# A change to a kernel

A Trainium2 kernel in raw Bass. Each change is traced through the code before it is run; then its result is given, and at the end why.

## The inputs

From the reference program:

~~~python
kernel_name = 'mk_macaron_d1_jaxref_r8_d968ab'
_drawn_inputs = setup_inputs
def setup_inputs(seed: int=0):
    np.random.seed(seed)
    _w = jnp.asarray
    def _L0_attn_setup():
        import jax, jax.numpy as jnp
        import numpy as np
        D_MODEL = 128
        N_HEADS = 4
        N_KV_HEADS = 2
        HEAD_DIM = D_MODEL // N_HEADS
        N_REP = N_HEADS // N_KV_HEADS
        EPS_RMS = 1e-06
        EPS_NORM = 1e-12
        def _rmsnorm(x, w):
            var = jnp.mean(jnp.square(x), axis=-1, keepdims=True)
            return x * jax.lax.rsqrt(var + EPS_RMS) * w
        def _l2norm(x):
            n = jnp.sqrt(jnp.sum(jnp.square(x), axis=-1, keepdims=True))
            return x / jnp.maximum(n, EPS_NORM)
        key = jax.random.key(seed)
        ks = jax.random.split(key, 8)
        B, L = (2, 512)
        s = 0.02
        return {'x': jax.random.normal(ks[0], (B, L, D_MODEL), dtype=jnp.float32), 'norm_w': jnp.ones((D_MODEL,), dtype=jnp.float32), 'Wq': jax.random.normal(ks[1], (D_MODEL, N_HEADS * HEAD_DIM), dtype=jnp.float32) * s, 'Wk': jax.random.normal(ks[2], (D_MODEL, N_KV_HEADS * HEAD_DIM), dtype=jnp.float32) * s, 'Wv': jax.random.normal(ks[3], (D_MODEL, N_KV_HEADS * HEAD_DIM), dtype=jnp.float32) * s, 'Wo': jax.random.normal(ks[4], (N_HEADS * HEAD_DIM, D_MODEL), dtype=jnp.float32) * s, 'gate': jnp.asarray(0.1, dtype=jnp.float32), 'log_temperature': jnp.asarray(np.log(10.0), dtype=jnp.float32)}
    _L0_attn_in = _L0_attn_setup()
    def _L0_ffn_setup():
        import jax, jax.numpy as jnp
        import numpy as np
        DIM = 128
        HIDDEN = 384
        SCALE = 1.0 / 127.0
        def _dequant(w_int, dtype):
            return w_int.astype(dtype) * jnp.asarray(SCALE, dtype)
        key = jax.random.key(seed)
        k_x, k_g, k_u, k_d = jax.random.split(key, 4)
        x = jax.random.normal(k_x, (4, 256, DIM), dtype=jnp.float32)
        w_gate = jax.random.randint(k_g, (HIDDEN, DIM), -127, 128, dtype=jnp.int32)
        w_up = jax.random.randint(k_u, (HIDDEN, DIM), -127, 128, dtype=jnp.int32)
        w_down = jax.random.randint(k_d, (DIM, HIDDEN), -127, 128, dtype=jnp.int32)
        return {'x': x, 'w_gate': w_gate, 'w_up': w_up, 'w_down': w_down}
    _L0_ffn_in = _L0_ffn_setup()
    _d = {'L0_attn_x': _L0_attn_in['x'], 'L0_attn_norm_w': _L0_attn_in['norm_w'], 'L0_attn_Wq': _L0_attn_in['Wq'], 'L0_attn_Wk': _L0_attn_in['Wk'], 'L0_attn_Wv': _L0_attn_in['Wv'], 'L0_attn_Wo': _L0_attn_in['Wo'], 'L0_attn_gate': _L0_attn_in['gate'], 'L0_attn_log_temperature': _L0_attn_in['log_temperature'], 'L0_ffn_w_gate': _L0_ffn_in['w_gate'], 'L0_ffn_w_up': _L0_ffn_in['w_up'], 'L0_ffn_w_down': _L0_ffn_in['w_down']}
    _x0 = _d['L0_attn_x']
    _d['L0_attn_x'] = jax.random.normal(jax.random.fold_in(jax.random.key(seed), 1), (8, 1024, 128), dtype=_x0.dtype)
    del _x0
    return _d
def setup_inputs(seed=0):
    import zlib
    import numpy as np
    out = dict(_drawn_inputs(seed))
    spreads = {'L0_attn_norm_w': (1.0, 0.6)}
    factors = {'L0_attn_Wq': 64.0, 'L0_attn_Wk': 64.0, 'L0_attn_Wv': 64.0, 'L0_attn_Wo': 64.0}
    for name, (base, spread) in spreads.items():
        noise = np.random.default_rng([zlib.crc32(name.encode()), seed]).standard_normal(out[name].shape)
        drawn = base * np.exp(spread * noise) if base else spread * noise
        out[name] = jnp.asarray(drawn.astype(out[name].dtype))
    for name, factor in factors.items():
        out[name] = (out[name] * factor).astype(out[name].dtype)
    return out
~~~

## The kernel

This version passes the check below. Parts that the changes do not touch are left out, as marked.

~~~python
import concourse.bass as bass
from concourse import mybir
from contextlib import ExitStack
dt = mybir.dt
ALU = mybir.AluOpType
ACT = mybir.ActivationFunctionType
AXX = mybir.AxisListType.X
def macaron_kernel(nc, x, norm_w, wq, wk, wv, wo, gate, log_temp, w_gate, w_up, w_down, out):
    f32, f16, bf16, i32 = dt.float32, dt.float16, dt.bfloat16, dt.int32
    P = 128
    B, L, D = x.shape
    HID = w_gate.shape[0]
    NJ = HID // P
    DQ, DK = wq.shape[1], wk.shape[1]
    HD = 32
    NH, NKV = DQ // HD, DK // HD
    NQK = NH + NKV
    TPC = 4
    CH = TPC * P
    NT = B * L // P
    NC = NT // TPC
    TPB = L // P
    QCS = L // CH
# ... lines 24 to 30 left out
    with ctx:
        def sb(name, shape, d=f32):
            return ctx.enter_context(nc.sbuf_tensor(name, shape, d))
        def sem(name):
            return ctx.enter_context(nc.semaphore(name))
        X = sb("X", [P, NT, D])
        ident16 = sb("ident16", [P, P], f16)
        ident32 = sb("ident32", [P, P])
        causal = sb("causal", [P, P], bf16)
        ones32 = sb("ones32", [P, HD])
# ... lines 41 to 44 left out
        nhalf = sb("nhalf", [P, TPC * NQK])
        w_int = sb("w_int", [P, 3 * NJ, P], i32)
        w_flt = sb("w_flt", [P, 3 * NJ, P])
        w_nat = sb("w_nat", [P, 2, 3 * NJ, P], f16)
        WT = sb("WT", [P, 2, 3 * NJ, P], f16)
        qkvo = sb("qkvo", [P, DQ + 2 * DK + D])
        QKVO = sb("QKVO", [P, 2, DQ + 2 * DK + D], f16)
# ... lines 52 to 75 left out
        XT = [sb(f"XT{i}", [P, 2, CH], f16) for i in range(2)]
        NW = 1
        WD = sb("WD", [P, NW, P])
        SG = sb("SG", [P, NJ, CH])
        H = [sb(f"H{i}", [P, NJ, CH]) for i in range(2)]
        HH = [sb(f"HH{i}", [P, NJ - NW, CH], f16) for i in range(2)]
        HL = [sb(f"HL{i}", [P, NJ - NW, CH], f16) for i in range(2)]
        AMV = [sb(f"AMV{i}", [P, TPC, 2]) for i in range(2)]
        AN = [sb(f"AN{i}", [P, TPC, P]) for i in range(2)]
        AS = [sb(f"AS{i}", [P, 2, TPC, P], f16) for i in range(2)]
        rv = [sb(f"rv{i}", [P, TPC]) for i in range(2)]
        RMS = [sb(f"RMS{i}", [P, TPC]) for i in range(2)]
        A1 = [sb(f"A1{i}", [P, TPC]) for i in range(2)]
        B1 = [sb(f"B1{i}", [P, TPC]) for i in range(2)]
        SQ = sb("SQ", [P, TPC, NQK * HD])
# ... lines 91 to 99 stand in the diff
        RD = sb("RD", [P, CH])
        MX = sb("MX", [P, 2, TPC, NH])
        MN = sb("MN", [P, TPC, NH])
        bridge = sb("bridge", [P, 1])
        ON = sb("ON", [P, CH])
        OH = sb("OH", [P, CH], f16)
        OL = sb("OL", [P, CH], f16)
        ps = ctx.enter_context(nc.psum_tensor("ps", [P, 8, CH], f32))
        bank = [ps[:, 2 * i:2 * i + 2, :] for i in range(4)]
        G, U = ps[:, 0:NJ, :], ps[:, NJ:2 * NJ, :]
        XP = bank[3][:, 0, :]
        DN = bank[3][:, 1, :].rearrange("p (t d) -> p t d", t=TPC)
        SCORES = bank[0:2]
        PVD = bank[2][:, :, :]
        MB = [bank[3][:, i, :] for i in range(2)]
        w_bank = [bank[2][:, 0, :], bank[2][:, 1, :], bank[0][:, 1, :]]
        s_xin = [sem(f"s_xin{i}") for i in range(2)]
        (s_w, s_wo_in, s_one, s_wready, s_wprep, s_wt, s_wpe, s_kact, s_const) = [sem("s_" + n) for n in (
            "w", "wo_in", "one", "wready", "wprep", "wt", "wpe", "kact", "const")]
        (s_stat, s_rstd, s_xn, s_xp, s_xh, s_xl, s_gate, s_up, s_silu, s_h, s_hh, s_hl, s_dn,
         s_res, s_out, s_wd) = [sem("s_" + n) for n in (
            "stat", "rstd", "xn", "xp", "xh", "xl", "gate", "up", "silu", "h", "hh", "hl", "dn",
            "res", "out", "wd")]
        (a_stat, a_rstd, a_coef, a_xn, a_y, a_xh, a_xl, a_sq, a_ss, a_r, a_qn, a_hi, a_h2, a_lo, a_full,
# ... lines 124 to 129 stand in the diff
                step(i, i)
            with eng.Fori(0, (n - head - tail) // 2) as it:
                for u in range(2):
                    step(head + u, it * 2 + (head + u))
            for i in range(n - tail, n):
                step(i, i)
        def pipeline(eng, ops, early=(), after={}):
            lo, hi = min(o for o, _ in ops), max(o for o, _ in ops)
            first = 2 - lo
            first += (NC - hi - first) % 2
# ... lines 140 to 143 left out
            for i in range(-hi, first):
                step(i, i)
            with eng.Fori(0, (NC - hi - first) // 2) as it:
                for u in range(2):
                    step(first + u, it * 2 + (first + u))
# ... lines 149 to 152 left out
        def tiles(c):
            return X[:, bass.ds(c * TPC, TPC), :] if not isinstance(c, int) else \
                X[:, c * TPC:(c + 1) * TPC, :]
        def tile(c, t):
            if isinstance(c, int):
                return X[:, c * TPC + t, :]
            return X[:, bass.ds(c * TPC + t, 1), :].rearrange("p t d -> p (t d)")
        def ffn_dve(e, ph, when, after={}):
# ... lines 161 to 178 left out
            def x_lo(k, c):
                e.wait_ge(s_xh, c + NC * ph + 1)
                e.tensor_tensor(XT[k % 2][:, 1, :], XP, XT[k % 2][:, 0, :], ALU.subtract)\
                    .then_inc(s_xl, 1)
            def hidden(k, c):
# ... lines 184 to 188 left out
                e.scalar_tensor_tensor(H[k % 2][:, :, :], SG[:, :, :], k_isilu[:, 0:1], U,
                                       ALU.mult, ALU.mult).then_inc(s_h, 1)
            def residual(k, c):
                e.wait_ge(s_dn, c + NC * ph + 1)
                e.scalar_tensor_tensor(tiles(c), DN, k_ffn[:, 0:1], tiles(c),
                                       ALU.mult, ALU.add).then_inc(s_res, 1)
# ... lines 195 to 206 left out
        def ffn_pool(e, ph, when, after={}):
            def rstd(k, c):
# ... lines 209 to 214 left out
                e.tensor_tensor(NM[k % 2][:, :], MV[k % 2][:, :, 0], minus[:, :], ALU.mult)\
# ... lines 216 to 220 left out
                e.tensor_tensor(NB[k % 2][:, :], NM[k % 2][:, :], RS[k % 2][:, :], ALU.mult)\
                    .then_inc(s_rstd, 1)
            def h_lo(k, c):
                e.wait_ge(s_hh, c + NC * ph + 1)
                e.tensor_tensor(HL[k % 2][:, :, :], H[k % 2][:, NW:, :], HH[k % 2][:, :, :],
                                ALU.subtract).then_inc(s_hl, 1)
# ... lines 227 to 232 left out
        def ffn_act(e, ph, when, after={}):
# ... lines 234 to 242 left out
            def x_hi(k, c):
                g = c + NC * ph
                e.wait_ge(s_xp, g + 1)
                if k >= 2 or ph:
                    e.wait_ge(s_up, g - 1)
                e.activation(XT[k % 2][:, 0, :], XP, ACT.Copy).then_inc(s_xh, 1)
# ... lines 249 to 254 left out
            def h_hi(k, c):
                e.wait_ge(s_h, c + NC * ph + 1)
                e.activation(HH[k % 2][:, :, :], H[k % 2][:, NW:, :], ACT.Copy).then_inc(s_hh, 1)
# ... lines 258 to 262 left out
            pipeline(e, [(0, silu), (2, x_hi), (3, normalise), (0, h_hi)], early, after)
        def ffn_pe(e, ph, low, when=1):
# ... lines 265 to 272 left out
            def products(k, w, out):
                passes = [(0, 0), (0, 1)] + [(1, 0)] * low
                for j in range(NJ):
                    for a, (wp, xp) in enumerate(passes):
                        i = e.matmul(out[:, j, :], WT[:, wp, w * NJ + j, :], XT[k % 2][:, xp, :],
# ... lines 278 to 290 left out
            def down(k, c):
# ... lines 292 to 297 left out
                passes = [(hp, wp, j) for hp, wp in [(0, 0), (1, 0)] + [(0, 1)] * low
                          for j in range(NW, NJ)]
                for a, (hp, wp, j) in enumerate(passes):
                    for t in range(TPC):
                        e.matmul(DN[:, t, :],
                                 (HH, HL)[hp][k % 2][:, j - NW, t * P:(t + 1) * P],
# ... lines 304 to 306 left out
                    for t in range(TPC):
                        i = e.matmul(DN[:, t, :], H[k % 2][:, j, t * P:(t + 1) * P], WD[:, j, :],
                                     start=False, stop=j == NW - 1, skip_group_check=True)
                i.then_inc(s_dn, 1)
            early = [(x_t, 0)]
            if when == 0:
                x_t(0, 0)
                return
            pipeline(e, [(1, gate_), (-1, down), (1, up), (3, x_t)], early)
# ... lines 316 to 336 stand in the diff
                                and not (u == ("wo", 1) and k == 0)])
            seq = [(None, u) for u in planned(FIRST) + planned(LATE)] + \
                  [(k, u) for k in range(B) for g in range(NG) for u in uses_in(k, g)] + \
                  [(B, ("wo", 1))]
            reads = {a_cp: 0, a_free: 0}
            USE = {}
            for n, (k, u) in enumerate(seq):
                s = a_cp if u[0] == "qkv" else a_free
                reads[s] += 1
                USE[k, u] = (n, s, reads[s])
            in_batch = [u for g in range(NG) for u in uses_in(1, g)]
            PER = {a_cp: sum(u[0] == "qkv" for u in in_batch),
                   a_free: sum(u[0] != "qkv" for u in in_batch), a_full: len(in_batch)}
            def at_batch(s, k, b, v):
                return v if k is None or isinstance(b, int) else v + (b - k) * PER[s]
            def await_full(e, k, b, u):
                n = USE[k, u][0]
                e.wait_ge(a_full, at_batch(a_full, k, b, n + 1))
                return MB[n % 2]
            def await_read(e, k, b, u):
                n, s, v = USE[k, u]
                e.wait_ge(s, at_batch(s, k, b, v))
            return uses_in, await_full, await_read, seq, USE
        def width(g):
            qc, i = groups[g]
            return CH - max(0, i - TPC * qc) * P
        def att_pe(e, shift):
            uses_in, _, await_read, seq, USE = bank_uses(shift)
# ... lines 365 to 382 stand in the diff
                                      stop=True, skip_group_check=True)
                i_.then_inc(a_s, 1)
            def weigh(k, b, g):
                qc, i = groups[g]
                n = width(g)
                G = b * NG + g
                e.wait_ge(a_exp, 2 * G + 2)
                again = i == 0 and k * QCS + qc >= 1
                if again:
                    e.wait_ge(a_pvc, 2 * (b * QCS + qc) - 1)
                done = i >= TPC * qc
                for h in range(NH):
                    v0 = DQ + DK + HD * (h // 2)
                    e.matmul(PVD[HD * h:HD * h + HD, 0, CH - n:CH], V[k % 2][:, i, v0:v0 + HD],
                             PT[g % 2][:, h, 0:n], start=i == 0, stop=done, skip_group_check=True)
                if again:
                    e.wait_ge(a_pvc, 2 * (b * QCS + qc))
                for h in range(NH):
                    i_ = e.matmul(PVD[HD * h:HD * h + HD, 1, CH - n:CH], ones32[:, :],
                                  PT[g % 2][:, h, 0:n], start=i == 0, stop=done,
                                  skip_group_check=True)
                i_.then_inc(a_pv, 1)
            def use(k, b, u):
                rb = 0 if k is None else b + 1 if u[0] != "wo" else b - u[1]
                n = USE[k, u][0]
                q = n % 2
                if n >= 2:
                    pk, pu = seq[n - 2]
                    if k is None or isinstance(b, int):
# ... lines 412 to 454 stand in the diff
                else:
                    e.wait_ge(a_ol, rb * 2 + u[1] + 1)
                    for t in range(TPC):
                        for a, (o_, wp) in enumerate([(OH, 0), (OL, 0), (OH, 1)]):
# ... lines 459 to 465 stand in the diff
            scores(0, 0, 0, 0)
            scores(0, 0, 0, 1)
            def step(k, b):
                for g in range(NG):
                    if g + 1 < NG:
                        scores(k, b, g + 1, 0)
                        scores(k, b, g + 1, 1)
                    elif k + 1 < B:
                        scores(k + 1, b + 1, 0, 0)
# ... lines 475 to 481 left out
            drive(e, step, B, 1, 3)
            use(B, B, ("wo", 1))
            await_read(e, B, B, ("wo", 1))
        def att_act(e, shift, first=None):
            _, await_full, await_read, _, _ = bank_uses(shift)
            def exps(k, b, g):
                n = width(g)
                G = b * NG + g
                for hp in range(2):
                    e.wait_ge(a_s, 2 * G + hp + 1)
                    if hp == 0 and k * NG + g >= 2:
# ... lines 493 to 502 stand in the diff
                    src = await_full(e, k, b, ("qkv", half, c))
                    t0 = half * TPC + 2 * c
                    e.activation(V[kk % 2][:, t0:t0 + 2, :], src.rearrange("p (t n) -> p t n", t=2),
                                 ACT.Copy).then_inc(a_cp, 1)
                await_read(e, k, b, ("qkv", half, 1))
                t0 = half * TPC
                if not (isinstance(m, int) and m < 1):
                    e.wait_ge(a_ss, 2 * m - 1)
                e.activation(SQ[:, :, :], V[kk % 2][:, t0:t0 + TPC, 0:DQ + DK], ACT.Square)\
# ... lines 512 to 518 stand in the diff
            def pv_out(m, G, first=False):
                e.wait_ge(a_pv, G)
                if not first:
                    e.wait_ge(a_on, m)
# ... lines 523 to 529 stand in the diff
            stack_hi(0, 0)
            exps(0, 0, 0)
            stack_hi(1, 1)
            def step(k, b):
                m0 = 2 * (b + 1)
                for g in range(NG):
                    if g == 0 and k >= 1:
                        pv_out(b * 2 - 1, b * NG)
                    if g == G0:
                        pv_out(b * 2, b * NG + G0, k == 0)
                    if g + 1 < NG:
                        exps(k, b, g + 1)
                    elif k + 1 < B:
                        exps(k + 1, b + 1, 0)
                    if g == 2 and k >= 1:
                        o_hi(b * 2 - 1)
                    if g == 6:
                        o_hi(b * 2)
# ... lines 548 to 561 stand in the diff
            o_hi(B * 2 - 1)
        def att_pool(e, first=None):
            def rstds(m, half):
                e.wait_ge(a_stat, 2 * m + 2)
                if not (isinstance(m, int) and m < 2):
                    e.wait_ge(a_y, m - 1)
                e.tensor_tensor(rv[half][:, :], AMV[half][:, :, 1], eps_ln[:, :], ALU.add).then_inc(a_coef, 1)
                e.wait_ge(a_coef, 5 * m + 1)
                e.tensor_tensor(RMS[half][:, :], rv[half][:, :], eps_rms[:, :], ALU.mult).then_inc(a_coef, 1)
                e.wait_ge(a_coef, 5 * m + 2)
# ... lines 572 to 576 left out
                e.tensor_tensor(B1[half][:, :], rv[half][:, :], AMV[half][:, :, 0], ALU.mult).then_inc(a_coef, 1)
            def x_lo(m, half):
                e.wait_ge(a_xh, m + 1)
                e.tensor_tensor(AS[half][:, 1, :, :], AN[half][:, :, :], AS[half][:, 0, :, :],
                                ALU.subtract).then_inc(a_xl, 1)
            def norms(m, half):
                e.wait_ge(a_ss, 2 * m + 2)
                if not (isinstance(m, int) and m < 2):
                    e.wait_ge(a_qn, m - 1)
                e.tensor_tensor(R[half][:, :, :], SS[half][:, :, :],
                                nhalf[:, :].rearrange("p (t h) -> p t h", t=TPC), ALU.pow)\
# ... lines 588 to 597 stand in the diff
            if first is not None:
                {"rstds": rstds, "x_lo": x_lo}[first[0]](first[1], first[1])
                return
            norms(0, 0)
            stack_lo(0, 0)
            norms(1, 1)
            rstds(2, 0)
            stack_lo(1, 1)
            rstds(3, 1)
            x_lo(2, 0)
            x_lo(3, 1)
            def step(k, b):
                m0 = 2 * (b + 1)
                nxt = k + 1 < B
                if k >= 1:
                    o_lo(b * 2 - 1)
                if nxt:
                    norms(m0, 0)
                    norms(m0 + 1, 1)
                    stack_lo(m0, 0)
                o_lo(b * 2)
                if k + 2 < B:
                    rstds(m0 + 2, 0)
                if nxt:
                    stack_lo(m0 + 1, 1)
                if k + 2 < B:
                    rstds(m0 + 3, 1)
                    x_lo(m0 + 2, 0)
                    x_lo(m0 + 3, 1)
            drive(e, step, B, 1, 3)
            ffn_pool(e, 1, 0)
            o_lo(B * 2 - 1)
        def att_dve(e, shift, first=None):
            _, await_full, await_read, _, _ = bank_uses(shift)
            def stats(m, c, half):
                if not (isinstance(m, int) and m < 2):
                    e.wait_ge(a_coef, 5 * m - 5)
                if not (isinstance(m, int) and m < 1):
# ... lines 636 to 644 left out
            def normalise(m, c, half):
                e.wait_ge(a_rstd, m + 1)
                if not (isinstance(m, int) and m < 2):
                    e.wait_ge(a_xl, m - 1)
                for t in range(TPC):
                    i = e.tensor_scalar(AN[half][:, t, :], tile(c, t), AMV[half][:, t, 0:1],
                                        RMS[half][:, t:t + 1], ALU.subtract, ALU.mult)
                i.then_inc(a_xn, 1)
            def add_norm(m, c, half):
                e.wait_ge(a_coef, 5 * m + 5)
                e.wait_ge(a_xn, m + 1)
                for t in range(TPC):
# ... lines 657 to 666 stand in the diff
                    e.wait_ge(a_r, m - 1)
                e.tensor_reduce(SS[half][:, :, :], SQ[:, :, :].rearrange("p t (h d) -> p t h d", d=HD),
                                AXX, ALU.add).then_inc(a_ss, 1)
                e.wait_ge(a_ss, 2 * m + 1)
                e.tensor_scalar(SS[half][:, :, :], SS[half][:, :, :], 1.0 / (QSCALE * QSCALE), k_lim[:, 0:1],
                                ALU.mult, ALU.max).then_inc(a_ss, 1)
            def unit(kk, m, half):
                e.wait_ge(a_r, m + 1)
                if not (isinstance(m, int) and m < 2):
                    e.wait_ge(a_lo, m - 1)
                t0 = half * TPC
                e.tensor_tensor(
                    QN[half][:, :, :, :],
                    V[kk % 2][:, t0:t0 + TPC, 0:DQ + DK].rearrange("p t (h d) -> p t h d", d=HD),
                    R[half][:, :, :].unsqueeze(3).to_broadcast([P, TPC, NQK, HD]), ALU.mult)\
                    .then_inc(a_qn, 1)
# ... lines 683 to 703 stand in the diff
                await_read(e, k, b, ("m", half, NH - 1, TPC - 1, half))
# ... lines 705 to 718 stand in the diff
                    e.wait_ge(a_ol, m)
                e.reciprocal(RD[:, :], PVS[:, 1, :]).then_inc(a_rd, 1)
                e.wait_ge(a_rd, m + 1)
                e.tensor_tensor(ON[:, :], PVS[:, 0, :], RD[:, :], ALU.mult).then_inc(a_on, 1)
            def wo_out(k, b, u, c):
                src = await_full(e, k, b, u).rearrange("p (t d) -> p t d", t=TPC)
                e.scalar_tensor_tensor(tiles(c), src, k_wo[:, 0:1], tiles(c), ALU.mult, ALU.add)\
                    .then_inc(a_free, 1)
            if first is not None:
# ... lines 728 to 735 stand in the diff
            stats(3, 3, 1)
# ... lines 737 to 743 stand in the diff
                add_norm(2 + half, 2 + half, half)
# ... lines 745 to 753 stand in the diff
                    sums(m0, 0)
                    sums(m0 + 1, 1)
                if k >= 1:
                    wo_out(k, b, ("wo", 1), b * 2 - 1)
                if nxt:
                    unit(k + 1, m0, 0)
                o_norm(b * 2, k == 0)
                if nxt:
                    stack_hi2(m0, 0)
                    if k + 2 < B:
                        stats(m0 + 2, m0 + 2, 0)
                    unit(k + 1, m0 + 1, 1)
# ... lines 766 to 772 stand in the diff
                    ffn_dve(e, 1, 0)
                wo_out(k, b, ("wo", 0), b * 2)
# ... lines 775 to 781 stand in the diff
            drive(e, step, B, 1, 3)
            o_norm(B * 2 - 1)
            wo_out(B, B, ("wo", 1), B * 2 - 1)
        def by_heat(e, att):
            hot = e.value_load(hotflag[0:1, 0:1], min_val=0, max_val=1)
            with e.If(hot > 0):
# ... lines 788 to 793 stand in the diff
            e.dma_start(X[:, 0:TPC, :], xt[:, 0:TPC, :]).then_inc(s_xin[0], 16)
            e.dma_start(w_int[:, 0:NJ, :], w_gate.rearrange("(j p) d -> p j d", p=P)).then_inc(s_w, 16)
            e.dma_start(w_int[:, NJ:2 * NJ, :], w_up.rearrange("(j p) d -> p j d", p=P))\
                .then_inc(s_w, 16)
            e.dma_start(w_int[:, 2 * NJ:3 * NJ, :], w_down.rearrange("d (j p) -> d j p", p=P))\
                .then_inc(s_w, 16)
            e.dma_start(X[:, TPC:2 * TPC, :], xt[:, TPC:2 * TPC, :]).then_inc(s_xin[1], 16)
            for c in range(2, NC):
# ... lines 802 to 807 stand in the diff
                    .then_inc(s_out, 16)
            e.wait_ge(s_out, NC * 16)
        @block.gpsimd
        def _(e):
            e.memset(ident16[:, :], 0.0)
            e.memset(ident32[:, :], 0.0)
            e.memset(causal[:, :], 0.0)
            e.memset(ones32[:, :], 1.0)
            e.memset(nhalf[:, :], -0.5)
            e.memset(eps_ln[:, :], LN_EPS)
            e.memset(eps_rms[:, :], RMS_EPS)
            e.memset(one[:, :], 1.0)
            e.memset(minus[:, :], -1.0)
# ... lines 821 to 828 stand in the diff
            e.affine_select(out=causal[:, :], in_=causal[:, :], compare_op=ALU.is_ge, fill=MASKED,
                            base=0, pattern=[[1, P]], channel_multiplier=-1).then_inc(s_const, 1)
            ffn_pool(e, 0, 0)
            e.wait_ge(s_wt, 3)
            e.tensor_tensor(WD[:, :, :], WT[:, 0, 2 * NJ:2 * NJ + NW, :], WT[:, 1, 2 * NJ:2 * NJ + NW, :],
                            ALU.add).then_inc(s_wd, 1)
            ffn_pool(e, 0, 1, {NC - 3: lambda: att_pool(e, ("rstds", 0)),
                               NC - 2: lambda: att_pool(e, ("rstds", 1)),
                               NC - 1: lambda: [att_pool(e, ("x_lo", h)) for h in range(2)]})
            att_pool(e)
            ffn_pool(e, 1, 1)
        @block.scalar
        def _(e):
# ... lines 842 to 844 left out
            e.dma_start(qkvo[:, NQKV:], wo).then_inc(s_wo_in, 16)
# ... lines 846 to 852 left out
            for r in range(3):
                e.wait_ge(s_wpe, 3 + r)
                lo, hi = 8 * r, min(8 * r + 8, 6 * NJ)
                src = w_bank[r].bitcast(f16).rearrange("p (j n) -> p j n", n=P)
                e.activation(w16[:, lo:hi, :], src[:, 0:hi - lo, :], ACT.Copy).then_inc(s_wt, 1)
            e.wait_ge(s_wready, 1)
            ffn_act(e, 0, 1, {NC - 1: lambda: [att_act(e, False, ("x_hi", h)) for h in range(2)]})
            e.wait_ge(s_wready, 2)
            by_heat(e, att_act)
            ffn_act(e, 1, 1)
        @block.vector
        def _(e):
# ... lines 865 to 877 left out
            link(e.tensor_scalar(qkvo[:, 0:NQKV], qkvo[:, 0:NQKV], normw[:, 0:1], None, ALU.mult))
# ... lines 879 to 886 left out
            e.tensor_scalar(m4[:, 3:4], m4[:, 2:3], 2.0, None, ALU.mult).then_inc(s_wprep, 1)
# ... lines 888 to 890 left out
            link(e.tensor_scalar(ipw[:, :].bitcast(i32), pw[:, :].bitcast(i32), -1.0,
                                 float(0x7f000000), ALU.mult, ALU.add))
            link(e.tensor_scalar(w_flt[:, 0:2 * NJ, :], w_flt[:, 0:2 * NJ, :], ipw[:, 0:1], None,
                                 ALU.mult))
            link(e.tensor_scalar(w_flt[:, 2 * NJ:, :], w_flt[:, 2 * NJ:, :], ipw[:, 1:2], None,
                                 ALU.mult))
            link(e.tensor_copy(w_nat[:, 0, :, :], w_flt[:, :, :]))
            e.tensor_tensor(w_nat[:, 1, :, :], w_flt[:, :, :], w_nat[:, 0, :, :], ALU.subtract)\
# ... lines 899 to 902 left out
            link(e.tensor_scalar(k_silu[:, :], pw[:, 0:1], 1.0 / 127.0, None, ALU.mult))
            link(e.reciprocal(k_isilu[:, :], k_silu[:, :]))
            link(e.tensor_scalar(k_ffn[:, :], k_silu[:, :], k_silu[:, 0:1], 0.5 / 127.0, ALU.mult,
                                 ALU.mult))
            link(e.tensor_scalar(k_ffn[:, :], k_ffn[:, :], pw[:, 1:2], None, ALU.mult))
            e.wait_ge(s_wpe, 6)
            link(e.tensor_reduce(lo1[:, :], bank[1][0:1, 1, 0:P], AXX, ALU.max))
            e.tensor_scalar(loflag[:, :], lo1[:, :], 0.0, None, ALU.is_gt).then_inc(s_wready, 1)
            def attention_weights():
                link(e.tensor_scalar(qkvo[:, 0:NQKV], qkvo[:, 0:NQKV], ipw[:, 2:3], None, ALU.mult))
                link(e.tensor_scalar(qkvo[:, NQKV:], qkvo[:, NQKV:], ipw[:, 3:4], None, ALU.mult))
                link(e.tensor_copy(QKVO[:, 0, :], qkvo[:, :]))
                link(e.tensor_tensor(QKVO[:, 1, :], qkvo[:, :], QKVO[:, 0, :], ALU.subtract))
                link(e.tensor_scalar(k_lim[:, :], ipw[:, 2:3], ipw[:, 2:3], None, ALU.mult))
                link(e.tensor_scalar(k_lim[:, :], k_lim[:, :], (L2_MIN / QSCALE) ** 2, 1e-37, ALU.mult,
                                     ALU.max))
                link(e.tensor_scalar(k_wo[:, :], gate_t[:, :], pw[:, 2:3], pw[:, 3:4], ALU.mult, ALU.mult))
                e.wait_ge(s_kact, 1)
                link(e.tensor_scalar(hotflag[:, :], k_exp[0:1, 0:1], HOT, None, ALU.is_gt))
                e.tensor_scalar(k_exp[:, :], k_exp[:, :], 1.0 / (QSCALE * QSCALE), None, ALU.mult)\
                    .then_inc(s_wready, 1)
# ... lines 924 to 929 left out
            by_heat(e, att_dve)
            ffn_dve(e, 1, 1)
        @block.tensor
        def _(e):
# ... lines 934 to 942 left out
            for r in range(3):
                dst = w_bank[r].bitcast(f16)
                for a, (s, j) in enumerate(blocks[8 * r:8 * r + 8]):
                    i = e.transpose(dst[:, a * P:(a + 1) * P], w_nat[:, s, j, :], ident16[:, :])
# ... lines 947 to 952 left out
            e.wait_ge(s_wready, 1)
# ... lines 954 to 961 left out
            e.wait_ge(s_wready, 2)
            by_heat(e, att_pe)
# ... lines 964 to 985 left out
~~~

## The check

Each version is built for the chip and then run in the instruction-level simulator with its race detector on. The run must end, and the outputs must be finite and agree with the reference within bounds. A version can fail by a data race, a semaphore race, a deadlock, NaN or inf, wrong values, a read of memory that it has not written, or a refusal by the build. The simulator fills memory that was never written with NaN and refuses most reads of bytes that still belong to an earlier tile.

## Change 1, to the kernel above

~~~diff
--- before.py
+++ after.py
@@ -91,9 +91,8 @@
         SS = [sb(f"SS{i}", [P, TPC, NQK]) for i in range(2)]
         R = [sb(f"R{i}", [P, TPC, NQK]) for i in range(2)]
         QN = [sb(f"QN{i}", [P, TPC, NQK, HD]) for i in range(2)]
-        ST = [sb(f"ST{i}", [P, TPC, NQK, 4, HD], f16) for i in range(2)]
-        QT = [sb(f"QT{i}", [P, NH, L], f16) for i in range(2)]
-        KT = [sb(f"KT{i}", [P, NKV, L], f16) for i in range(2)]
+        ST = [sb(f"ST{i}", [P, NQK, TPC, 4, HD], f16) for i in range(2)]
+        QKT = [sb(f"QKT{i}", [P, QCS, NQK, CH], f16) for i in range(2)]
         V = [sb(f"V{i}", [P, TPB, NQKV]) for i in range(2)]
         PT = [sb(f"PT{i}", [P, NH, CH]) for i in range(2)]
         PVS = sb("PVS", [P, 2, CH])
@@ -124,6 +123,7 @@
          a_free, a_cp, a_s, a_exp, a_pv, a_pvc, a_rd, a_on, a_oh, a_ol, a_mx) = [sem("a_" + n) for n in (
             "stat", "rstd", "coef", "xn", "y", "xh", "xl", "sq", "ss", "r", "qn", "hi", "h2", "lo",
             "full", "free", "cp", "s", "exp", "pv", "pvc", "rd", "on", "oh", "ol", "mx")]
+        d_x, d_t, d_u = [[sem(f"{n}{i}") for i in range(2)] for n in ("d_x", "d_t", "d_u")]
         block = ctx.enter_context(nc.Block())
         def drive(eng, step, n, head, tail):
             for i in range(head):
@@ -316,21 +316,18 @@
         groups = [(qc, i) for qc in range(QCS) for i in range(TPC * (qc + 1))]
         NG = len(groups)
         G0 = TPC
-        USES = {0: [("x", 0), ("x", 1)], 1: [("qkv", 0, 0), ("qkv", 0, 1)],
-                2: [("qkv", 1, 0), ("qkv", 1, 1)], 3: [("wo", 1)],
-                7: [("t", 0, 0), ("t", 0, 1)], 8: [("t", 0, 2), ("wo", 0)],
-                10: [("t", 1, 0), ("t", 1, 1)], 11: [("t", 1, 2)]}
-        MOVED = {0: [], 1: [], 2: USES[0], 3: USES[1], 4: USES[2]}
-        FIRST = [("x", 0), ("x", 1)] + [("qkv", h, c) for h in range(2) for c in range(2)] + \
-                [("t", 0, j) for j in range(3)]
-        LATE = [("t", 1, j) for j in range(3)]
+        USES = {1: [("qkv", 0, 0), ("qkv", 0, 1)], 2: [("qkv", 1, 0), ("qkv", 1, 1)],
+                3: [("wo", 1)], 8: [("rows", 0), ("wo", 0)], 11: [("rows", 1)]}
+        MOVED = {1: [], 2: [], 3: USES[1], 4: USES[2]}
+        FIRST = [("qkv", h, c) for h in range(2) for c in range(2)] + [("rows", 0)]
+        LATE = [("rows", 1)]
         def row_uses(half):
             return [("m", half, h, t, kb) for h in range(NH) for t in range(TPC)
-                    for kb in range(half + 1)] + [("u", half, j) for j in range(2)]
+                    for kb in range(half + 1)]
         def bank_uses(shift):
             def planned(us):
                 return [v for u in us
-                        for v in [u] + (row_uses(u[1]) if shift and u[0] == "t" and u[2] == 2 else [])]
+                        for v in ([u] if u[0] != "rows" else row_uses(u[1]) if shift else [])]
             def uses_in(k, g):
                 us = MOVED.get(g, USES.get(g, [])) if k == 0 else USES.get(g, [])
                 return planned([u for u in us if not (u[0] != "wo" and k == B - 1)
@@ -365,18 +362,16 @@
             def scores(k, b, g, hp):
                 qc, i = groups[g]
                 n = width(g)
-                q0 = (qc + 1) * CH - n
                 G = b * NG + g
                 if k * NG + g >= 1:
                     e.wait_ge(a_exp, 2 * G + hp - 1)
                 if hp == 0 and i == 0:
-                    u = ("u", qc, 1) if shift else ("t", qc, 2)
-                    await_read(e, *((k - 1, b - 1) if k else (None, None)), u)
+                    e.wait_ge((d_u if shift else d_t)[qc], b * 16 + 16)
                 diag = i >= TPC * qc
                 for h in range(2):
                     o = SCORES[hp][:, h, 0:n]
-                    i_ = e.matmul(o, KT[k % 2][:, hp, i * P:(i + 1) * P],
-                                  QT[k % 2][:, 2 * hp + h, q0:q0 + n], start=True, stop=True)
+                    i_ = e.matmul(o, QKT[k % 2][:, i // TPC, NH + hp, i % TPC * P:(i % TPC + 1) * P],
+                                  QKT[k % 2][:, qc, 2 * hp + h, CH - n:CH], start=True, stop=True)
                 if diag:
                     for h in range(2):
                         i_ = e.matmul(SCORES[hp][:, h, 0:P], ident16[:, :], causal[:, :], start=False,
@@ -412,43 +407,23 @@
                         await_read(e, pk, pk, pu)
                     else:
                         await_read(e, pk, b + (pk - k), pu)
-                m16 = MB[q].bitcast(f16)
-                if u[0] == "x":
+                if u[0] == "qkv":
                     half = u[1]
-                    e.wait_ge(a_xl, rb * 2 + half + 1)
-                    for part in range(2):
-                        for t in range(TPC):
-                            i_ = e.transpose(m16[:, (part * TPC + t) * P:(part * TPC + t + 1) * P],
-                                             AS[half][:, part, t, :], ident16[:, :])
-                elif u[0] == "qkv":
-                    half = u[1]
-                    await_read(e, k, b, ("x", half))
+                    e.wait_ge(d_x[half], rb * 16 + 16)
                     for t in range(2):
                         tt = 2 * u[2] + t
                         for a, (xp, wp) in enumerate([(0, 0), (1, 0), (0, 1)]):
                             i_ = e.matmul(MB[q][:, t * NQKV:(t + 1) * NQKV],
                                           XT[half][:, xp, tt * P:(tt + 1) * P],
                                           QKVO[:, wp, 0:NQKV], start=a == 0, stop=a == 2)
-                elif u[0] in "tu":
-                    if u[0] == "t":
-                        e.wait_ge(a_lo, rb * 2 + u[1] + 1)
-                        e.wait_ge(a_h2, rb * 2 + u[1] + 1)
-                    else:
-                        e.wait_ge(a_mx, (rb * 2 + u[1] + 1) * 3)
-                    for h in range(2):
-                        for t in range(TPC):
-                            i_ = e.transpose(
-                                m16[:, (h * TPC + t) * P:(h * TPC + t + 1) * P],
-                                ST[u[1]][:, t, 2 * u[2] + h, :, :].rearrange("p s d -> p (s d)"),
-                                ident16[:, :])
                 elif u[0] == "m":
                     half, h, t, kb = u[1:]
                     if (h, t, kb) == (0, 0, 0):
-                        await_read(e, k, b, ("t", half, 2))
+                        e.wait_ge(d_t[half], rb * 16 + 16)
                     kp = 0 if k is None else (k + 1) % 2
                     n_ = CH if kb < half else (t + 1) * P
-                    i_ = e.matmul(MB[q][:, 0:n_], QT[kp][:, h, half * CH + t * P:half * CH + t * P + P],
-                                  KT[kp][:, h // 2, kb * CH:kb * CH + n_], start=True, stop=True)
+                    i_ = e.matmul(MB[q][:, 0:n_], QKT[kp][:, half, h, t * P:(t + 1) * P],
+                                  QKT[kp][:, kb, NH + h // 2, 0:n_], start=True, stop=True)
                     if kb == half:
                         i_ = e.matmul(MB[q][:, t * P:(t + 1) * P], causal[:, :], ident16[:, :],
                                       start=False, stop=True, skip_group_check=True)
@@ -459,7 +434,7 @@
                             i_ = e.matmul(MB[q][:, t * P:(t + 1) * P], o_[:, t * P:(t + 1) * P],
                                           QKVO[:, wp, NQKV:], start=a == 0, stop=a == 2)
                 i_.then_inc(a_full, 1)
-            first = [u for k, u in seq if k is None and u[:2] not in (("t", 1), ("m", 1), ("u", 1))]
+            first = [u for k, u in seq if k is None and u[:2] != ("m", 1)]
             late = [u for k, u in seq if k is None and u not in first]
             for u in first:
                 use(None, None, u)
@@ -493,10 +468,10 @@
                         e.wait_ge(a_pv, G - 1)
                     e.activation(PT[g % 2][:, 2 * hp:2 * hp + 2, 0:n], SCORES[hp][:, :, 0:n], ACT.Exp,
                                  scale=k_exp[:, 0:1]).then_inc(a_exp, 1)
-            def x_hi(m, half, k, b):
+            def x_hi(m, half):
                 e.wait_ge(a_xn, m + 1)
                 if m is not half:
-                    await_full(e, k, b, ("x", half))
+                    e.wait_ge(d_x[half], (m - half) * 8)
                 e.activation(AS[half][:, 0, :, :], AN[half][:, :, :], ACT.Copy).then_inc(a_xh, 1)
             def qkv_out(kk, m, k, b, half):
                 for c in range(2):
@@ -512,7 +487,10 @@
                     .then_inc(a_sq, 1)
             def stack_hi(m, half):
                 e.wait_ge(a_qn, m + 1)
-                e.activation(ST[half][:, :, :, 0, :], QN[half][:, :, :, :], ACT.Copy).then_inc(a_hi, 1)
+                if not (isinstance(m, int) and m < 2):
+                    e.wait_ge((d_u if shift else d_t)[half], (m - half) * 8)
+                e.activation(ST[half][:, :, :, 0, :].rearrange("p h t d -> p t h d"),
+                             QN[half][:, :, :, :], ACT.Copy).then_inc(a_hi, 1)
             def o_hi(m):
                 e.wait_ge(a_on, m + 1)
                 e.activation(OH[:, :], ON[:, :], ACT.Copy).then_inc(a_oh, 1)
@@ -523,7 +501,7 @@
                 for i in range(2):
                     e.activation(PVS[:, i, :], PVD[:, i, :], ACT.Copy).then_inc(a_pvc, 1)
             if first is not None:
-                x_hi(first[1], first[1], None, None)
+                x_hi(first[1], first[1])
                 return
             for half in range(2):
                 qkv_out(0, half, None, None, half)
@@ -548,14 +526,14 @@
                     if k + 1 < B:
                         if k == 0 and g == 1:
                             for half in range(2):
-                                x_hi(2 + half, half, None, None)
+                                x_hi(2 + half, half)
                         g_ = g - 2 if k == 0 else g
                         if g_ in (1, 2):
                             qkv_out(k + 1, m0 + (g_ == 2), k, b, int(g_ == 2))
                         if g in (5, 7):
                             stack_hi(m0 + (g == 7), int(g == 7))
                     if k + 2 < B and g in (9, 10):
-                        x_hi(m0 + 2 + (g == 10), int(g == 10), k, b)
+                        x_hi(m0 + 2 + (g == 10), int(g == 10))
             drive(e, step, B, 1, 3)
             pv_out(B * 2 - 1, B * NG)
             ffn_act(e, 1, 0)
@@ -588,10 +566,11 @@
                     .then_inc(a_r, 1)
             def stack_lo(m, half):
                 e.wait_ge(a_hi, m + 1)
-                e.tensor_tensor(ST[half][:, :, 0:NH, 2, :], QN[half][:, :, 0:NH, :],
-                                ST[half][:, :, 0:NH, 0, :], ALU.subtract)
-                e.tensor_tensor(ST[half][:, :, NH:NQK, 1, :], QN[half][:, :, NH:NQK, :],
-                                ST[half][:, :, NH:NQK, 0, :], ALU.subtract).then_inc(a_lo, 1)
+                qn = QN[half].rearrange("p t h d -> p h t d")
+                e.tensor_tensor(ST[half][:, 0:NH, :, 2, :], qn[:, 0:NH, :, :],
+                                ST[half][:, 0:NH, :, 0, :], ALU.subtract)
+                e.tensor_tensor(ST[half][:, NH:NQK, :, 1, :], qn[:, NH:NQK, :, :],
+                                ST[half][:, NH:NQK, :, 0, :], ALU.subtract).then_inc(a_lo, 1)
             def o_lo(m):
                 e.wait_ge(a_oh, m + 1)
                 e.tensor_tensor(OL[:, :], ON[:, :], OH[:, :], ALU.subtract).then_inc(a_ol, 1)
@@ -657,10 +636,6 @@
                     i = e.tensor_scalar(tile(c, t), tile(c, t), A1[half][:, t:t + 1], B1[half][:, t:t + 1],
                                         ALU.mult, ALU.subtract)
                 i.then_inc(a_y, 1)
-            def xt_out(k, b, half):
-                src = await_full(e, k, b, ("x", half))
-                e.tensor_copy(XT[half][:, :, :], src.bitcast(f16).rearrange("p (s n) -> p s n", s=2))\
-                    .then_inc(a_free, 1)
             def sums(m, half):
                 e.wait_ge(a_sq, m + 1)
                 if not (isinstance(m, int) and m < 2):
@@ -683,21 +658,13 @@
             def stack_hi2(m, half):
                 e.wait_ge(a_hi, m + 1)
                 if shift:
-                    e.memset(ST[half][:, :, 0:NH, 3, 0:2], 0.0)
-                e.tensor_copy(ST[half][:, :, 0:NH, 1, :], ST[half][:, :, 0:NH, 0, :])
-                e.tensor_copy(ST[half][:, :, NH:NQK, 2, :], ST[half][:, :, NH:NQK, 0, :]).then_inc(a_h2, 1)
-            def t_out(kk, k, b, half, j, u="t"):
-                src = await_full(e, k, b, (u, half, j)).bitcast(f16)
-                src = src.rearrange("p (h n) -> p h n", h=2)
-                cols = slice(half * CH, half * CH + CH)
-                dst = QT[kk % 2][:, 2 * j:2 * j + 2, cols] if j < 2 else KT[kk % 2][:, :, cols]
-                e.tensor_copy(dst, src).then_inc(a_free, 1)
-            def transposed(kk, m, k, b, half):
-                for j in range(3):
-                    t_out(kk, k, b, half, j)
+                    e.memset(ST[half][:, 0:NH, :, 3, 0:2], 0.0)
+                e.tensor_copy(ST[half][:, 0:NH, :, 1, :], ST[half][:, 0:NH, :, 0, :])
+                e.tensor_copy(ST[half][:, NH:NQK, :, 2, :], ST[half][:, NH:NQK, :, 0, :]).then_inc(a_h2, 1)
+            def rows(m, k, b, half):
                 if not shift:
                     return
-                for _, h, t, kb in [u[1:] for u in row_uses(half) if u[0] == "m"]:
+                for _, h, t, kb in [u[1:] for u in row_uses(half)]:
                     src = await_full(e, k, b, ("m", half, h, t, kb))
                     e.tensor_reduce(MX[:, kb, t, h:h + 1], src[:, 0:CH if kb < half else (t + 1) * P],
                                     AXX, ALU.max).then_inc(a_free, 1)
@@ -705,14 +672,11 @@
                 e.tensor_tensor(MN[:, :, :], MX[:, 0, :, :], MX[:, half, :, :], ALU.max)\
                     .then_inc(a_mx, 1)
                 e.wait_ge(a_mx, 3 * m + 1)
-                e.tensor_scalar(ST[half][:, :, 0:NH, 3, 0], MN[:, :, :], -1.0, None, ALU.mult)\
+                st = [ST[half][:, 0:NH, :, 3, i].rearrange("p h t -> p t h") for i in range(2)]
+                e.tensor_scalar(st[0], MN[:, :, :], -1.0, None, ALU.mult).then_inc(a_mx, 1)
+                e.wait_ge(a_mx, 3 * m + 2)
+                e.scalar_tensor_tensor(st[1], MN[:, :, :], -1.0, st[0], ALU.mult, ALU.subtract)\
                     .then_inc(a_mx, 1)
-                e.wait_ge(a_mx, 3 * m + 2)
-                e.scalar_tensor_tensor(ST[half][:, :, 0:NH, 3, 1], MN[:, :, :], -1.0,
-                                       ST[half][:, :, 0:NH, 3, 0], ALU.mult, ALU.subtract)\
-                    .then_inc(a_mx, 1)
-                for j in range(2):
-                    t_out(kk, k, b, half, j, "u")
             def o_norm(m, first=False):
                 e.wait_ge(a_pvc, 2 * m + 2)
                 if not first:
@@ -728,8 +692,6 @@
                 {"stats": stats, "normalise": normalise, "add_norm": add_norm}[first[0]](
                     first[1], first[1], first[1])
                 return
-            for half in range(2):
-                xt_out(None, None, half)
             sums(0, 0)
             sums(1, 1)
             stats(2, 2, 0)
@@ -737,7 +699,7 @@
             for half in range(2):
                 unit(0, half, half)
                 stack_hi2(half, half)
-                transposed(0, half, None, None, half)
+                rows(half, None, None, half)
             for half in range(2):
                 normalise(2 + half, 2 + half, half)
             for half in range(2):
@@ -745,9 +707,6 @@
             def step(k, b):
                 m0 = (b + 1) * 2
                 nxt = k + 1 < B
-                if nxt:
-                    xt_out(k, b, 0)
-                    xt_out(k, b, 1)
                 if k >= 1:
                     o_norm(b * 2 - 1)
                 if nxt:
@@ -766,7 +725,7 @@
                     if k + 2 < B:
                         stats(m0 + 3, m0 + 3, 1)
                     stack_hi2(m0 + 1, 1)
-                    transposed(k + 1, m0, k, b, 0)
+                    rows(m0, k, b, 0)
                     if k + 2 < B:
                         normalise(m0 + 2, m0 + 2, 0)
                 if not nxt:
@@ -775,7 +734,7 @@
                 if k + 2 < B:
                     normalise(m0 + 3, m0 + 3, 1)
                 if nxt:
-                    transposed(k + 1, m0 + 1, k, b, 1)
+                    rows(m0 + 1, k, b, 1)
                 if k + 2 < B:
                     add_norm(m0 + 2, m0 + 2, 0)
                     add_norm(m0 + 3, m0 + 3, 1)
@@ -788,6 +747,35 @@
                 att(e, True)
             with e.Else():
                 att(e, False)
+        def turn(e, shift):
+            def x(m):
+                e.wait_ge(a_xl, m + 1)
+                if m >= 2:
+                    e.wait_ge(a_cp, 2 * m - 2)
+                e.dma_start(XT[m % 2].rearrange("p s (t n) -> p (s t) n", n=P),
+                            AS[m % 2].rearrange("p s t n -> p (s t) n"), transpose=True)\
+                    .then_inc(d_x[m % 2], 16)
+            def stack(m, heads, done):
+                e.dma_start(QKT[m // QCS % 2][:, m % 2, 0:heads, :].rearrange("p h (t n) -> p (h t) n", n=P),
+                            ST[m % 2][:, 0:heads, :, :, :].rearrange("p h t s d -> p (h t) (s d)"),
+                            transpose=True).then_inc(done, 16)
+            def qk(m):
+                e.wait_ge(a_lo, m + 1)
+                e.wait_ge(a_h2, m + 1)
+                if m // QCS >= 2:
+                    e.wait_ge(a_exp, (m // QCS - 1) * 2 * NG)
+                stack(m, NQK, d_t[m % 2])
+                if shift:
+                    e.wait_ge(a_mx, 3 * m + 3)
+                    stack(m, NH, d_u[m % 2])
+            x(0)
+            x(1)
+            for k in range(B):
+                for half in range(2):
+                    qk(2 * k + half)
+                for half in range(2):
+                    if k + 1 < B:
+                        x(2 * k + 2 + half)
         on_all = [[0, P], [1, 1]]
         @block.sync
         def _(e):
@@ -802,6 +790,8 @@
                 e.wait_ge(s_xin[c % 2], (c // 2) * 16)
                 e.dma_start(X[:, c * TPC:(c + 1) * TPC, :], xt[:, c * TPC:(c + 1) * TPC, :])\
                     .then_inc(s_xin[c % 2], 16)
+            e.wait_ge(s_wready, 2)
+            by_heat(e, turn)
             for c in range(NC):
                 e.wait_ge(s_res, NC + c + 1)
                 e.dma_start(ot[:, c * TPC:(c + 1) * TPC, :], X[:, c * TPC:(c + 1) * TPC, :])\
@@ -821,8 +811,8 @@
             e.memset(ST[0][:, :, :, 3, :], 0.0)
             e.memset(ST[1][:, :, :, 3, :], 0.0).then_inc(s_const, 1)
             e.wait_ge(s_const, 1)
-            e.memset(ST[0][:, :, NH:NQK, 3, 0:2], 1.0)
-            e.memset(ST[1][:, :, NH:NQK, 3, 0:2], 1.0)
+            e.memset(ST[0][:, NH:NQK, :, 3, 0:2], 1.0)
+            e.memset(ST[1][:, NH:NQK, :, 3, 0:2], 1.0)
             for m in (ident16, ident32):
                 e.affine_select(out=m[:, :], in_=m[:, :], compare_op=ALU.not_equal, fill=1.0, base=0,
                                 pattern=[[-1, P]], channel_multiplier=1)
~~~

### Trace

1. Hunks in order.
 - ST is relaid as [P, NQK, TPC, 4, HD]; QT and KT merge into QKT [P, QCS, NQK, CH].
 - Six semaphores are added: d_x, d_t, d_u, two each.
 - USES, MOVED, FIRST, LATE and row_uses lose the "x", "t" and "u" uses of MB.
 - `scores` waits d_t/d_u and reads QKT.
 - PE `use` drops its transposes; qkv waits d_x, "m" waits d_t.
 - ACT `x_hi` and `stack_hi` wait on DMA semaphores.
 - Pool `stack_lo`, DVE `stack_hi2` and the MN writes follow the new ST.
 - xt_out and t_out go; `transposed` becomes `rows`.
 - SP gets `turn`, with DMA transposes, under by_heat.
 - The memsets of ST are reindexed.

2. Sizes: B=8, QCS=2, NQK=6, NG=12, NC=16. QKT holds 2·6·512·2 = 12288 B each; QT+KT held 8192+4096 = 12288. ST keeps 6144 B. Space is unchanged.

3. DMA legality. The source ST view is [128, 24, 128] f16 and the destination is [128, 24, 128]; the x form is [128, 8, 128]. The dtype is 2-byte, 128 partitions is a multiple of 16, the destination is SBUF and SP is HWDGE, as the Trainium skill's DMA page requires for a transpose. That page also warns that two transposing streams corrupt each other: all the printed transposes issue from SP, so there is one stream. Read blockwise, dst[(s d), h, t·128+p] = ST[p,h,t,(s d)], which is what the old PE transpose and copy put in QT/KT. The builder's treatment of the middle dimension is not printed.

4. Addresses. `scores` reads K at QKT[.., i//4, NH+hp, (i%4)·128..] and Q at [qc, 2hp+h, CH-n:CH]. Old q0=(qc+1)·CH-n is the same column within half qc. For qc=1, i=5: n=384, Q columns 128..511, K half 1 block 1. Correct. "m" likewise: kb<half reads 512 columns, else (t+1)·128. The `rearrange` views in stack_hi, stack_lo and st[] pair p,t,h,d consistently and keep at most three free dims, as stack_lo had before.

5. XT and AS. x(m) waits a_xl ≥ m+1, then m≥2 waits a_cp ≥ 2m-2. For m=2: a_cp ≥ 2, both bank reads of m=0, each after the PE matmuls that read XT[0]. PE waits `rb*16+16`: rb=0 gives 16, rb=1 gives 32. x_hi(m) waits (m-half)·8: m=2 gives 16, m=15 gives 112, which is seven transposes on d_x[1], the last being m=13. AS is then free. The next increment needs that x_hi, so no wait can be met by another DMA's partial counts.
 Does x(0) overwrite XT[0] while the phase-0 FFN still reads it? Pool's x_lo needs a_xh from ACT's hook at NC-1. ACT's own ops end with h_hi(15), which needs s_h from `hidden`, which follows the up product. The body that places the hook in the step is left out; the hook at the last ACT index fits that order.

6. ST and QKT. qk(m) waits a_lo and a_h2 ≥ m+1, so slots 0,1,2 are written; slot 3 is Pool's memset, before stack_lo on the same queue. stack_hi(m≥2) waits 16·(m//2), so the last DMA has read ST. `stack_hi2` and `stack_lo` follow a_hi, so they inherit that. QKT reuse at m=4: a_exp ≥ 24, all exps of batch 0, hence all its scores. At m=15: a_exp ≥ 144, batches 0..5. Right.
 Hot branch: the second stack waits a_mx ≥ 3m+3. Each `rows` increments three times: max, -MN, remainder. The max follows all reductions, which follow the "m" matmuls, which followed d_t[half]. So the first DMA has landed before the second overwrites Q, and the heads 0..3 written are not read at that moment. Scores waiting only d_u has d_t covered by PE's own earlier wait.

7. Can a score wait d_t[1] ≥ 16b+16 be met by a later DMA? Batch b+1's DMA on d_t[1] needs stack_hi at g=7 of step b, after exps of groups past G0=4, so after PE passed that wait.

8. Bank counts. Cold in_batch: 4 qkv + wo1 + wo0 = 6; hot adds 16+32 = 54 in all. Both are even, so symbolic b keeps bank parity. Cold seq: n=0..3 initial; batch 0 has qkv 4..7 and wo0 at 8; batch 1 has qkv 9..12, wo1 13, wo0 14; batch 2 begins at 15.
 Suspicion: label k=1, qkv(0,0) is n=9 and waits seq[7], qkv(1,1) of batch 0. In the loop's second trip, b=3, the real predecessor in bank 1 is n=19, wo1 of batch 2, whose a_free is not in that wait. Batch 0 has no wo1, so the static neighbour is wrong for b=3. Formerly the batch tail was t(1,1), t(1,2), so this did not arise.
 Is it ordered otherwise? PE issued wo0 of batch 2 (g=8) before this use, after `wait_ge(a_ol, rb*2 + u[1] + 1)` = 5. That is o_lo(4), after o_hi(4), after a_on ≥ 5 from o_norm(4). In DVE's step, `wo_out(k, b, ("wo", 1), b*2-1)` stands before `o_norm(b*2)`. The skill's engine page calls DVE a strict FIFO, and o_norm's reciprocal and multiply are later ops with semaphore waits between. The MB[1] read is finished. The suspicion closes on the a_ol chain.
 n=10 waits seq[8], wo0, with value 1+2·2=5 at b=3: batch 2's wo0 is the fifth a_free. Right. Batch 7: wo1 n=45, wo0 n=46, final wo1 n=47; the old numbers were 109, 110, 111, so the parity against XP is kept.

9. First use of MB[1], which is DN. It was x(1) behind a_xl ≥ 2; now qkv(0,0,1) sits behind d_x[0] ≥ 16, hence a_xl ≥ 1. Does residual(15) read DN before that? The placement of normalise(0) and normalise(1) in the DVE hooks is left out. ACT and Pool each do both halves in one hook, so little suggests they are split. This remains a small open risk.

10. Deadlock. SP order: x0,x1,qk0,qk1,x2,x3,qk2,... Start: qk(0) needs stack_hi(0), free of exps. ACT then exps(0,0,0), fed by scores behind d_t[0] or d_u[0]; then stack_hi(1), stack_hi2(1), qk(1). Hot: PE "m" half 1 is in `late`, after the first scores. x(2) needs x_hi(2) at k=0, g=1, behind DVE normalise(2) and d_x[0] ≥ 16; PE wants it at g=3 by MOVED, and ACT at g_=1, g=3. Middle, b=3: x(8) follows qk(7), finished for batch 3 before scores at G0; x_hi at g=9 waits `a_xn`, and d_x only of the x already issued. Last: qk(15), no x(16); x_hi stops at k+2<B. SP then takes the s_res waits. No cycle.

11. V: ACT's qkv_out follows a_full, after PE's earlier weigh reads; unit's reads precede via a_qn. Removed DVE copies guarded XT and QT/KT, now covered by steps 5 and 6. SP's hotflag load is behind s_wready ≥ 2, incremented after the linked write.

12. The riskiest new access is PE's reuse of MB[1] by qkv(0,0) in the loop at b=3, closed by wo0's a_ol wait. The remaining doubts are the 3-D transpose form and the FFN-to-attention handover in unprinted lines. The forecast is a pass.

Verdict before the run: it passes the check (chance of passing: 75 in 100).

### Result

The version passed the check. It also gave the right result on a Trainium2 chip.

## Why change 1 passed

A near version failed with a semaphore race:

~~~text
SemaphoreRace: PE (I-10219) waits for semaphore $153 a_d_x >= 16, which can be met by SP (I-237) (incremented it to 16) and also by SP (I-239) (incremented it to 32): on hardware the wait may pass after either.
~~~

From that version to this one (the hunks that bear on the fault; 4 others are left out):

~~~diff
--- before.py
+++ after.py
@@ -121,7 +121,8 @@
             "res", "out", "wd")]
         (a_stat, a_rstd, a_coef, a_xn, a_y, a_xh, a_xl, a_sq, a_ss, a_r, a_qn, a_hi, a_h2, a_lo, a_full,
-         a_free, a_cp, a_s, a_exp, a_pv, a_pvc, a_rd, a_on, a_oh, a_ol, a_mx, d_x, d_t, d_u) = [sem("a_" + n) for n in (
+         a_free, a_cp, a_s, a_exp, a_pv, a_pvc, a_rd, a_on, a_oh, a_ol, a_mx) = [sem("a_" + n) for n in (
             "stat", "rstd", "coef", "xn", "y", "xh", "xl", "sq", "ss", "r", "qn", "hi", "h2", "lo",
-            "full", "free", "cp", "s", "exp", "pv", "pvc", "rd", "on", "oh", "ol", "mx", "d_x", "d_t", "d_u")]
+            "full", "free", "cp", "s", "exp", "pv", "pvc", "rd", "on", "oh", "ol", "mx")]
+        d_x, d_t, d_u = [[sem(f"{n}{i}") for i in range(2)] for n in ("d_x", "d_t", "d_u")]
         block = ctx.enter_context(nc.Block())
         def drive(eng, step, n, head, tail):
@@ -409,5 +410,5 @@
                 if u[0] == "qkv":
                     half = u[1]
-                    e.wait_ge(d_x, (rb * 2 + half) * 16 + 16)
+                    e.wait_ge(d_x[half], rb * 16 + 16)
                     for t in range(2):
                         tt = 2 * u[2] + t
@@ -471,5 +472,5 @@
                 e.wait_ge(a_xn, m + 1)
                 if m is not half:
-                    e.wait_ge(d_x, 16 * m - 16)
+                    e.wait_ge(d_x[half], (m - half) * 8)
                 e.activation(AS[half][:, 0, :, :], AN[half][:, :, :], ACT.Copy).then_inc(a_xh, 1)
             def qkv_out(kk, m, k, b, half):
@@ -754,5 +755,5 @@
                 e.dma_start(XT[m % 2].rearrange("p s (t n) -> p (s t) n", n=P),
                             AS[m % 2].rearrange("p s t n -> p (s t) n"), transpose=True)\
-                    .then_inc(d_x, 16)
+                    .then_inc(d_x[m % 2], 16)
             def stack(m, heads, done):
                 e.dma_start(QKT[m // QCS % 2][:, m % 2, 0:heads, :].rearrange("p h (t n) -> p (h t) n", n=P),
~~~

The change moves the transposes from PE and MB to DMAs on SP. The easiest place to break is their completion count. `turn` issues `x(0)` and `x(1)` with no wait on the first DMA's completion between them, so both can be in flight.

In the near version both incremented one `d_x`, and PE's first qkv waited for 16. The message names this: the wait "can be met by" the increment to 16 and also by the one to 32. The Trainium skill's DMA page gives the chip's rule: when two DMAs in flight share a semaphore, the later one's engine completions can fill the count before the earlier has landed.

Here `.then_inc(d_x[m % 2], 16)` and `e.wait_ge(d_x[half], rb * 16 + 16)` give each half its own count. Within one half the next DMA is held back. `x(2)` waits `a_cp` ≥ 2, which ACT raises only after PE has passed `d_x[0]` ≥ 16 and filled both banks. It also waits `a_xl` ≥ 3, behind `x_hi(2)`, whose `(m - half) * 8` is 16. At m=15 the value is 112, the seven transposes m=1, 3, ..., 13.

The version passed in the simulator and gave the right result on a chip. The near version's result on a chip: not run.

The trace in hindsight. The forecast was right. Step 5 decided it for `d_x`, and step 7 asked the same of `d_t[1]`. Step 5 gives x_hi as the reason that "no wait can be met by another DMA's partial counts". That covers ACT's wait and PE's too, since the next increment is then ordered after the increments that both waits count. The line `e.wait_ge(a_cp, 2 * m - 2)`, which the step quoted only for the reuse of XT, also orders it after PE's wait.

Step 9 is false in "ACT and Pool each do both halves in one hook": Pool's rstds stand in two hooks, at NC - 3 and NC - 2; only x_hi and x_lo do both halves at NC - 1. Step 9 also rested on left-out DVE hooks, and step 3 left the transpose's middle dimension open. The pass and the chip run show no fault from either.

The recounts in step 8 (n=21 after n=19, `a_ol` 5, `a_free` 5) hold.

To carry over. When engine transposes become DMAs that can be in flight together, check that each such DMA that is waited for on its own has its own semaphore, and that the next DMA on that semaphore cannot be issued until the previous count is complete or every wait for it has passed.
